# A change to a kernel

A Trainium2 kernel in raw Bass. Each change is traced through the code before it is run; then its result is given, and at the end why.

## The inputs

From the reference program:

~~~python
kernel_name = 'mk_prb_d1_jaxref_r4_c1c510'
~~~

The reference program's inputs, by name, type and shape:

~~~text
L0_attn_x: float32 [4, 512, 512]
L0_attn_ln1_g: float32 [512]
L0_attn_ln1_b: float32 [512]
L0_attn_ln2_g: float32 [512]
L0_attn_ln2_b: float32 [512]
L0_attn_tm_g: float32 [512]
L0_attn_tm_b: float32 [512]
L0_attn_time_decay: float32 [512]
L0_attn_time_first: float32 [512]
L0_attn_Wk: float32 [512, 512]
L0_attn_Wv: float32 [512, 512]
L0_attn_Wr: float32 [512, 512]
L0_attn_Wo: float32 [512, 512]
L0_attn_bo: float32 [512]
L0_attn_cm_g: float32 [512]
L0_attn_cm_b: float32 [512]
L0_attn_Wck: float32 [512, 2048]
L0_attn_Wcv: float32 [2048, 512]
L0_attn_Wcr: float32 [512, 512]
L0_ffn_Wq: float32 [512, 512]
L0_ffn_Wk: float32 [512, 512]
L0_ffn_Wv: float32 [512, 512]
L0_ffn_Wo: float32 [512, 512]
L0_ffn_w_ln1: float32 [512]
L0_ffn_w_ln2: float32 [512]
L0_ffn_Wr: float32 [8, 512]
L0_ffn_Wg: float32 [8, 1024, 512]
L0_ffn_Wu: float32 [8, 1024, 512]
L0_ffn_Wd: float32 [8, 512, 1024]
~~~

## The kernel

This version passes the check below. Parts that the changes do not touch are left out, as marked.

~~~python
from contextlib import ExitStack
import concourse.bass as bass
from concourse import mybir
F32 = mybir.dt.float32
F32R = mybir.dt.float32r
BF16 = mybir.dt.bfloat16
ALU = mybir.AluOpType
ACT = mybir.ActivationFunctionType
AX = mybir.AxisListType
P = 128
B, S, H = 4, 512, 512
TT = S // P
HC = H // P
HEADS, HD = 16, 32
# ... lines 15 to 22 left out
TILE = 256
# ... lines 24 to 38 left out
def time_mix_phase(nc, psum, ident, d):
    with ExitStack() as ctx:
        def sb(name, shape, dt=F32):
            return ctx.enter_context(nc.sbuf_tensor("tm_" + name, shape, dt))
        def sem(name):
            return ctx.enter_context(nc.semaphore("tm_" + name))
# ... lines 45 to 47 left out
        wo = sb("wo", [P, HC, H])
# ... lines 49 to 51 left out
        rows = sb("rows", [P, 4, H])
# ... lines 53 to 56 left out
        xn = sb("xn", [P, TT, H])
        t1 = sb("t1", [P, TT, H])
        t2 = sb("t2", [P, TT, H])
        xT = sb("xT", [P, HC, S + 2])
# ... lines 61 to 65 left out
        junk = sb("junk", [P, S])
# ... lines 67 to 73 left out
        spare = sb("spare", [P, 8])
        minus_half = sb("minus_half", [P, TT])
        const_in = sem("const_in")
# ... lines 77 to 79 left out
        consts_ready = sem("consts_ready")
# ... lines 81 to 95 left out
        v_done = sem("v_done")
# ... lines 97 to 109 left out
        tokens = "(j p) h -> p j h"
        block = ctx.enter_context(nc.Block())
        @block.sync
        def _(sp):
# ... lines 114 to 136 left out
        def _(pool):
# ... lines 138 to 169 left out
        def _(act):
# ... lines 171 to 218 left out
        def _(dve):
# ... lines 220 to 228 left out
            def moments(src, turn, eps):
                base = turn * 10
# ... lines 231 to 292 left out
        def _(pe):
            def turn(bank, base):
                for c in range(HC):
                    for j in range(TT):
                        t = pe.transpose(psum[bank + c][:, j * P:(j + 1) * P], t2[:, j, c * P:(c + 1) * P], ident)
                    t.then_inc(turned, 1)
# ... lines 299 to 341 left out
def channel_mix_phase(nc, psum, d, routing):
# ... lines 343 to 346 left out
    tokens = "(j p) h -> p j h"
    with ExitStack() as ctx:
        def sb(nm, shape, dt=F32):
            return ctx.enter_context(nc.sbuf_tensor("cm_" + nm, shape, dt))
        def sem(nm):
            return ctx.enter_context(nc.semaphore("cm_" + nm))
# ... lines 353 to 364 left out
        rows = sb("rows", [P, TT, H])
        spare = sb("spare", [P, 8])
# ... lines 367 to 388 left out
        def _(sp):
# ... lines 390 to 410 left out
        def _(pool):
# ... lines 412 to 428 left out
        def _(act):
# ... lines 430 to 444 left out
            def turn(it, last):
                for s in range(STEPS):
                    if s == 0:
                        split(1, it, it * STEPS)
                    if s == B and not last:
                        split(0, it + 1, it * STEPS + B)
                    if not (last and s == STEPS - 1):
                        up(it * STEPS + s + 1, s + 1)
# ... lines 453 to 458 left out
        def _(dve):
# ... lines 460 to 473 left out
            def product(g, s):
                for m in range(CK):
                    dve.wait_ge(relu_ready, g * CK + m + 1)
                    dve.wait_ge(a_lo_ready, g * CK + m + 1)
                    dve.scalar_tensor_tensor(a[:, m, :], up_bank[m][:, :], 0.0, relu[:, m, :],
                                             ALU.max, ALU.mult).then_inc(a_full, 1)
                for m in range(CK):
                    dve.wait_ge(a_hi_ready, g * CK + m + 1)
                    dve.tensor_tensor(a_lo[:, s % 2, m, :], a[:, m, :], a_hi[:, s % 2, m, :].bitcast(F32),
                                      ALU.subtract).then_inc(a_lo_ready, 1)
            def accumulate(g, s):
                for j in range(TT):
# ... lines 486 to 488 left out
                    dve.tensor_tensor(acc[:, t, :], y_bank[j][:, :], acc[:, t, :], ALU.add).then_inc(y_free, 1)
            def gate(b):
                dve.wait_ge(res_loaded, b * 32 + 32)
                dve.wait_ge(y_free, 4 * TT + TURNS * STEPS * TT - (B - 1 - b) * TT)
                for j in range(TT):
                    dve.tensor_tensor(rc[:, j, :], rc[:, j, :], acc[:, b * TT + j, :], ALU.mult).then_inc(gated, 1)
                for j in range(TT):
                    dve.wait_ge(gated, b * 2 * TT + j + 1)
                    dve.tensor_tensor(pre[:, j, :], pre[:, j, :], rc[:, j, :], ALU.add).then_inc(gated, 1)
            def turn(it, last):
                for s in range(STEPS):
                    if s == 0:
                        split(1, it)
                    if s == B and not last:
                        split(0, it + 1)
                    if not (last and s == STEPS - 1):
                        product(it * STEPS + s + 1, s + 1)
                    accumulate(it * STEPS + s, s)
                    if last and s > B:
                        gate(s - B - 1)
# ... lines 509 to 515 left out
        def _(pe):
# ... lines 517 to 539 left out
            def turn(it, last):
                for s in range(STEPS):
                    if not (last and s == STEPS - 1):
                        up(it * STEPS + s + 1, s + 1, it + (s + 1) // STEPS)
                    down(it * STEPS + s, s)
# ... lines 545 to 550 left out
class Router:
    def __init__(self, nc, ctx, rank_bank, total_bank, routing):
        def sb(nm, shape, dt=F32):
            return ctx.enter_context(nc.sbuf_tensor("rt_" + nm, shape, dt))
        def sem(nm):
            return ctx.enter_context(nc.semaphore("rt_" + nm))
# ... lines 557 to 561 left out
        self.before = sb("before", [P, P], BF16)
# ... lines 563 to 578 left out
        self.loaded = sem("loaded")
        self.consts = sem("consts")
        self.step = sem("step")
# ... lines 582 to 603 left out
    def on_dve(self, dve):
        steps = [0]
        def step(i):
            i.then_inc(self.step, 1)
            steps[0] += 1
            dve.wait_ge(self.step, steps[0])
        dve.wait_ge(self.loaded, 16)
# ... lines 611 to 614 left out
        dve.tensor_tensor(by_seq(self.member[:, :, :]), onehots[0], onehots[1], ALU.add).then_inc(self.member_ready, 1)
# ... lines 616 to 644 left out
def experts_phase(nc, psum, ident, routing, d):
# ... lines 646 to 653 left out
    with ExitStack() as ctx:
        def sb(nm, shape, dt=F32):
            return ctx.enter_context(nc.sbuf_tensor("ex_" + nm, shape, dt))
        def sem(nm):
            return ctx.enter_context(nc.semaphore("ex_" + nm))
# ... lines 659 to 670 left out
        spare = sb("spare", [P, 16])
# ... lines 672 to 695 left out
        rows = "(j p) h -> p j h"
# ... lines 697 to 701 left out
        def _(sp):
            def tile(n, p):
                sp.wait_ge(turned, n + 1)
                sp.dma_start(x_in[:, p, :, :],
                             d["tiles_in"][bass.ds(n * TILE, TILE), :].rearrange(rows, p=P)).then_inc(x_loaded[p], 16)
# ... lines 707 to 716 left out
        def _(pool):
            def low(g, s):
                for m in range(CK):
                    pool.wait_ge(a_hi_ready, g * CK + m + 1)
                    pool.tensor_tensor(a_lo[:, s % 2, m, :], a[:, m, :], a_hi[:, s % 2, m, :].bitcast(F32),
                                       ALU.subtract).then_inc(a_lo_ready, 1)
            def turn(it, last):
                for g, n, p, c in slots(it, last):
                    if not (last and c == C - 1):
                        low(g + 1, c + 1)
# ... lines 727 to 731 left out
        def _(act):
            def split_up(g, n, c):
                act.wait_ge(stage_in[c], n * 16 + 16)
                act.activation(w_hi[:, c % 2, UP], stage[:, c, UP], ACT.Copy).then_inc(wu_hi_ready, 1)
            def split_down(g, c):
                act.activation(w_hi[:, c % 2, DOWN], stage[:, c, DOWN], ACT.Copy).then_inc(wd_hi_ready, 1)
# ... lines 738 to 742 left out
            def up(g, s, first):
# ... lines 744 to 747 left out
                for m in range(CK):
# ... lines 749 to 751 left out
                    act.activation(a_hi[:, s % 2, m, :], a[:, m, :], ACT.Copy).then_inc(a_hi_ready, 1)
            def turn(it, last):
                for g, n, p, c in slots(it, last):
# ... lines 755 to 764 left out
                    if c == C - 1:
                        act.wait_ge(down_done, g + 2)
                        act.wait_ge(y_out[p], it * 16 + 16)
                        act.activation(y[:, p, 0, :], y_bank(p, 0)[:, :], ACT.Copy).then_inc(y_by_act, 1)
# ... lines 769 to 784 left out
        def _(dve):
            def low(dst, src, hi):
                return dve.tensor_tensor(dst, src, hi.bitcast(F32), ALU.subtract)
            def split_up(g, c):
                dve.wait_ge(wu_hi_ready, g + 1)
                low(w_lo[:, c % 2, UP], stage[:, c, UP], w_hi[:, c % 2, UP]).then_inc(wu_lo_ready, 1)
            def split_down(g, c):
                dve.wait_ge(wd_hi_ready, g + 1)
                low(w_lo[:, c % 2, DOWN], stage[:, c, DOWN], w_hi[:, c % 2, DOWN]).then_inc(wd_lo_ready, 1)
            def split_x(n, p):
                for k in range(HC):
                    dve.wait_ge(x_hi_ready, n * HC + (k // 2) * 2 + 2)
                    dve.scalar_tensor_tensor(x_lo[:, p, k, :], turn_bank[k // 2][:, k % 2 * TILE:(k % 2 + 1) * TILE],
                                             gain[:, V_W2, k:k + 1], x_hi[:, p, k, :].bitcast(F32),
                                             ALU.mult, ALU.subtract).then_inc(x_lo_ready, 1)
            def product(g):
                for m in range(CK):
                    dve.wait_ge(gate_ready, g * CK + m + 1)
                    dve.wait_ge(a_lo_ready, g * CK + m + 1)
                    dve.tensor_tensor(a[:, m, :], gate[:, m, :], up_bank[m][:, TILE:2 * TILE],
                                      ALU.mult).then_inc(a_full, 1)
            def turn(it, last):
                for g, n, p, c in slots(it, last):
                    if not (last and c >= C - 2):
                        split_up(g + 2, (c + 2) % C)
                    if not (last and c == C - 1):
                        split_down(g + 1, (c + 1) % C)
                    if c == 1 and not last:
                        split_x(n + 1, 1 - p)
                    if not (last and c == C - 1):
                        product(g + 1)
                    if c == C - 1:
                        dve.wait_ge(down_done, g + 2)
                        dve.wait_ge(y_out[p], it * 16 + 16)
                        dve.tensor_copy(y[:, p, 1, :], y_bank(p, 1)[:, :]).then_inc(y_by_dve, 1)
            for i, (sm, n) in enumerate(((down_done, 1), (wd_lo_ready, STAGES), (a_full, CK), (a_lo_ready, CK),
                                         (turned, 2), (y_by_act, 2), (y_by_dve, 2), (y_out[0], 16),
                                         (y_out[1], 16))):
                dve.memset(spare[:, i:i + 1], 0.0).then_inc(sm, n)
# ... lines 824 to 833 left out
        def _(pe):
            def turn_x(n, p, load, first):
# ... lines 836 to 838 left out
                for k in range(HC):
                    for j in range(TP):
                        at = k % 2 * TILE + j * P
# ... lines 842 to 869 left out
            def turn(it, last):
                for g, n, p, c in slots(it, last):
                    if c < C - 1:
                        up(g + 1, n, p, c + 1)
                    elif not last:
                        up(g + 1, n + 1, 1 - p, 0)
                    down(g, n, p, c)
                    if c == 1 and not last:
                        turn_x(n + 1, 1 - p, it + p, False)
# ... lines 879 to 883 left out
def combine_phase(nc, routing, d):
    slots, _, weights = routing
    tokens = "(j p) h -> p j h"
    with ExitStack() as ctx:
        def sb(nm, shape, dt=F32):
            return ctx.enter_context(nc.sbuf_tensor("co_" + nm, shape, dt))
        def sem(nm):
            return ctx.enter_context(nc.semaphore("co_" + nm))
# ... lines 892 to 899 left out
        def _(sp):
# ... lines 901 to 907 left out
        def _(pool):
# ... lines 909 to 916 left out
        def _(dve):
            for b in range(B):
                dve.wait_ge(pre_in, 16)
                dve.wait_ge(y_in[b], 16 * 2 * TT)
                for n in range(2):
                    for j in range(TT):
# ... lines 923 to 925 left out
                        dve.scalar_tensor_tensor(pre[:, t, :], y[:, t, n, :], weights[:, n, b, j:j + 1], pre[:, t, :],
                                                 ALU.mult, ALU.add).then_inc(added, 1)
def attention_phase(nc, psum, ident, ident_bf, causal, causal_t, d):
# ... lines 929 to 942 stand in the diff
        def shared(*tensors):
            with ExitStack() as shared_ctx:
                return [shared_ctx.enter_context(nc.sbuf_tensor("at_" + name, shape, dt)) for name, shape, dt in tensors]
        def sem(name):
            return ctx.enter_context(nc.semaphore("at_" + name))
        w_hi = sb("w_hi", [P, N_W, HC, H], F32R)
        w_lo = sb("w_lo", [P, N_W, HC, H], F32R)
# ... lines 950 to 972 stand in the diff
        mean_sq = sb("mean_sq", [P, 2, TT])
        rstd = sb("rstd", [P, 2, TT])
# ... lines 975 to 982 stand in the diff
        top = sb("top", [P, 2, TT])
        pick = sb("pick", [P, TT])
# ... lines 985 to 992 left out
        const_in = sem("const_in")
        w_in = sem("w_in")
        wo_hi_ready = sem("wo_hi_ready")
        wo_lo_ready = sem("wo_lo_ready")
        w_hi_ready = sem("w_hi_ready")
        w_lo_ready = sem("w_lo_ready")
        consts_ready = sem("consts_ready")
# ... lines 1000 to 1004 left out
        x_turned = sem("x_turned")
# ... lines 1006 to 1009 left out
        v_done = sem("v_done")
        q_hi_ready = sem("q_hi_ready")
        q_lo_ready = sem("q_lo_ready")
        k_hi_ready = sem("k_hi_ready")
        k_lo_ready = sem("k_lo_ready")
        v_hi_ready = sem("v_hi_ready")
        v_lo_ready = sem("v_lo_ready")
        q2_in = sem("q2_in")
        k2_in = sem("k2_in")
        scores_done = sem("scores_done")
# ... lines 1020 to 1022 left out
        max_in = sem("max_in")
        turned_scores_done = sem("turned_scores_done")
        exp_ready = sem("exp_ready")
# ... lines 1026 to 1034 stand in the diff
        proj_done = sem("proj_done")
        xp_ready = sem("xp_ready")
        pre_ready = sem("pre_ready")
        rows_turned = sem("rows_turned")
# ... lines 1039 to 1043 left out
        routes_ready = sem("routes_ready")
        x2_out = sem("x2_out")
        route_out = sem("route_out")
# ... lines 1047 to 1065 stand in the diff
                for n in range(2):
                    sp.wait_ge(max_rows_ready, b * 2 + n + 1)
                    sp.dma_start(
                        q2[STACK:STACK + 1, n * SETS:(n + 1) * SETS, :].bitcast(F32),
# ... lines 1070 to 1080 stand in the diff
                sp.wait_ge(routes_ready, b + 1)
                sp.dma_start(d["route"][b], routes[:, :]).then_inc(route_out, 16)
# ... lines 1083 to 1103 stand in the diff
            maxima(B - 1)
# ... lines 1105 to 1111 stand in the diff
        def _(pool):
            pool.memset(minus_half[:, :], -0.5).then_inc(consts_ready, 1)
# ... lines 1114 to 1124 stand in the diff
            def tail(b):
                inverse_root(1, b)
                pool.wait_ge(res_loaded, b * 32 + 32)
                pool.wait_ge(xp_ready, b * TT + TT)
                pool.tensor_tensor(base, base, xp, ALU.add).then_inc(pre_ready, 1)
# ... lines 1130 to 1135 left out
        def _(act):
# ... lines 1137 to 1142 left out
            def scaled(n, dst, src, b):
                act.wait_ge(rstd_ready[n], b + 1)
                for j in range(TT):
                    act.activation(dst[:, j, :], src[:, j, :], ACT.Copy,
                                   scale=rstd[:, n, j:j + 1]).then_inc(norm_ready[n], 1)
            def high(dst, bank, done, ready, b, gain=None):
                for c in range(HC):
                    act.wait_ge(done, b * HC + c + 1)
                    act.activation(dst[:, c, :], psum[bank + c][:, :], ACT.Copy,
                                   scale=1.0 if gain is None else vecs[:, gain, c:c + 1]).then_inc(ready, 1)
# ... lines 1153 to 1160 stand in the diff
                    act.wait_ge(max_in, b * 32 + 16)
                act.activation(max_rows[:, :], psum[bank][0:SETS, :], ACT.Copy,
                               scale=-1.0).then_inc(max_rows_ready, 1)
            def exps(b, i):
                act.wait_ge(turned_scores_done, b * HEADS + i + 1)
                if i:
                    act.wait_ge(p_lo_ready, b * HEADS + i)
                for n, (at, cols) in enumerate(PT_PARTS):
                    act.activation(p_full[:, at:at + cols], psum[3 + n][:, 0:cols], ACT.Exp,
                                   scale=QK_SCALE).then_inc(exp_ready, 1)
                act.wait_ge(exp_ready, (b * HEADS + i) * 3 + 3)
                if i >= 2:
                    act.wait_ge(heads_done, b * HEADS + i - 1)
                act.activation(p_hi[i % 2][:, :], p_full[:, :], ACT.Copy).then_inc(p_hi_ready, 1)
            def heads(b, more):
                for s in range(HEADS + LAG):
                    if s == 4 and more:
                        act.wait_ge(xn_loaded, b * 16 + 32)
                        act.wait_ge(k2_in, (b + 1) * 16 * 13)
                        squares(0, xn, junk, b + 1)
                    if s == SETS:
                        max_row(b, 0, 7)
                    if s == LAG - 1 and more:
                        scaled(0, xn, xn, b + 1)
                    if s == HEADS:
                        max_row(b, 1, 0)
# ... lines 1187 to 1197 stand in the diff
                act.wait_ge(gap_ready, b + 1)
                act.activation(odds[:, :], gap[:, :], ACT.Exp).then_inc(odds_ready, 1)
            act.wait_ge(xn_loaded, 16)
            squares(0, xn, junk1, 0)
            scaled(0, xn, xn, 0)
            act.wait_ge(w_in, 16)
# ... lines 1204 to 1228 stand in the diff
        @block.vector
        def _(dve):
            def mean(n, b):
                dve.wait_ge(sq_ready[n], b * TT + TT)
                dve.tensor_scalar(mean_sq[:, n, :], sq[:, n, :], 1.0 / H, RMS_EPS, ALU.mult,
                                  ALU.add).then_inc(mean_ready[n], 1)
            def low(dst, bank, hi, hi_ready, ready, b, gain=None):
                for c in range(HC):
                    dve.wait_ge(hi_ready, b * HC + c + 1)
                    if gain is None:
                        i = dve.tensor_tensor(dst[:, c, :], psum[bank + c][:, :], hi[:, c, :].bitcast(F32), ALU.subtract)
                    else:
                        i = dve.scalar_tensor_tensor(dst[:, c, :], psum[bank + c][:, :], vecs[:, gain, c:c + 1],
# ... lines 1242 to 1257 stand in the diff
                                      AX.X, ALU.max).then_inc(max_step, 1)
            def low_probs(b, i):
# ... lines 1260 to 1287 stand in the diff
                dve.wait_ge(res_loaded, b * 32 + 32)
                for j in range(TT):
                    dve.wait_ge(proj_done, b * TT + j + 1)
                    dve.tensor_tensor(xp[:, j, :], psum[4 + j][:, :], xp[:, j, :], ALU.add).then_inc(xp_ready, 1)
                mean(1, b)
            def per_tile(x):
                return x.unsqueeze(2).to_broadcast([P, TT, E])
            def routing(b):
                steps = [0]
                def step(i):
# ... lines 1298 to 1300 left out
                def one_hot(dst, src, n):
                    step(dve.tensor_reduce(top[:, n, :], src[:, :, :], AX.X, ALU.max))
# ... lines 1303 to 1309 left out
                step(dve.tensor_copy(logits[:, :, :], psum[4][:, 0:TT * E].rearrange("p (j e) -> p j e", e=E)))
                one_hot(first, logits, 0)
                step(dve.scalar_tensor_tensor(left[:, :, :], first, NEG, logits[:, :, :], ALU.mult, ALU.add))
                one_hot(second, left, 1)
                dve.tensor_tensor(gap[:, :], top[:, 1, :], top[:, 0, :], ALU.subtract).then_inc(gap_ready, 1)
                dve.wait_ge(odds_ready, b + 1)
                step(dve.tensor_scalar(odds1[:, :], odds[:, :], 1.0, None, ALU.add))
                step(dve.reciprocal(p1, odds1[:, :]))
                assert steps[0] == 14
                dve.tensor_tensor(p2, odds[:, :], p1, ALU.mult).then_inc(routes_ready, 1)
            mean(0, 0)
            for n in range(N_W):
                dve.wait_ge(w_hi_ready, n + 1)
# ... lines 1323 to 1347 stand in the diff
        def _(pe):
            def turn(src, bank, done):
                for c in range(HC):
                    for j in range(TT):
                        i = pe.transpose(psum[bank + c][:, j * P:(j + 1) * P], src[:, j, c * P:(c + 1) * P], ident)
                    i.then_inc(done, 1)
            def by_feature(n, bank, done):
                for m in range(HC):
                    for k in range(HC):
                        cols = slice(m * P, (m + 1) * P)
# ... lines 1358 to 1373 stand in the diff
                    pe.matmul(out[:, col:col + (j + 1) * P], lhsT=q2[0:STACK, i, j * P:(j + 1) * P],
                              rhs=k2[0:STACK, i, 0:(j + 1) * P], start=True, stop=False)
# ... lines 1376 to 1382 stand in the diff
                    pe.matmul(out[:, col:col + (TT - kt) * P], lhsT=k2[0:STACK + 1, i, kt * P:(kt + 1) * P],
                              rhs=q2[0:STACK + 1, i, kt * P:S], start=True, stop=False)
                    last = pe.matmul(out[:, col:col + P], lhsT=ident_bf, rhs=causal_t, start=False, stop=True)
                last.then_inc(turned_scores_done, 1)
            def turn_maxima(n, bank):
# ... lines 1388 to 1410 stand in the diff
                    if s < HEADS:
                        before = s - 2 if s <= LAG else s - 1
                        if before >= 0:
                            pe.wait_ge(max_step, (b * HEADS + before + 1) * TT)
                        scores(s, 3 * (s % 2) if s < LAG else 0)
                    if s == SETS:
                        pe.wait_ge(max_step, (b * HEADS + SETS) * TT)
                        turn_maxima(0, 7)
                    if s == HEADS:
                        pe.wait_ge(max_step, (b * HEADS + HEADS) * TT)
                        turn_maxima(1, 0)
                    i = s - LAG
                    if 0 <= i < HEADS:
                        if i % SETS == 0:
                            pe.wait_ge(max_in, b * 32 + (i // SETS + 1) * 16)
                        if i == 0:
                            pe.wait_ge(max_step, (b * HEADS + LAG) * TT)
# ... lines 1428 to 1441 stand in the diff
            def k(b):
                pe.wait_ge(q_lo_ready, b * HC + HC)
                by_feature(1, 0, k_done)
# ... lines 1445 to 1487 stand in the diff
        cleared = ctx.enter_context(nc.semaphore("c_cleared"))
        zeros = ctx.enter_context(nc.sbuf_tensor("c_zeros", [P, TILE * H // P], F32))
        block = ctx.enter_context(nc.Block())
        @block.gpsimd
        def _(pool):
# ... lines 1493 to 1498 left out
            for m in (ident, ident_bf):
                pool.affine_select(out=m[:, :], in_=m[:, :], compare_op=ALU.not_equal, fill=1.0, base=0,
# ... lines 1501 to 1510 left out
def build(nc, d):
# ... lines 1512 to 1516 left out
    with ExitStack() as ctx:
        psum = [ctx.enter_context(nc.psum_tensor(f"bank{n}", [P, 512], F32)) for n in range(8)]
# ... lines 1519 to 1522 left out
        routing = (ctx.enter_context(nc.sbuf_tensor("slots", [P, 2, B, TT], mybir.dt.int32)),
# ... lines 1524 to 1550 left out
        "w_at": np.stack([in_tiles(g["ffn_" + n].T) for n in ("Wq", "Wk", "Wv", "Wo")]),
# ... lines 1552 to 1567 left out
~~~

## The check

Each version is built for the chip and then run in the instruction-level simulator with its race detector on. The run must end, and the outputs must be finite and agree with the reference within bounds. A version can fail by a data race, a semaphore race, a deadlock, NaN or inf, wrong values, a read of memory that it has not written, or a refusal by the build. The simulator fills memory that was never written with NaN and refuses most reads of bytes that still belong to an earlier tile.

## Change 1, to the kernel above

~~~diff
--- before.py
+++ after.py
@@ -929,14 +929,18 @@
     N_W = 3
     LAG = 10
     SETS = HEADS // 2
-    VW = 2 * HD + 2
+    PAIR = 2 * HD
+    PAIRS = HEADS // 2
+    V_HI_COLS, V_HI_STEP, V_HI_TILE = 7 * HD, 4 * HD, 3 * HD
+    V_LO_COLS, V_LO_STEP, V_LO_TILE = 3 * HD, 2 * HD, HD
     S_AT = {3: (0, 0), 2: (1, 0), 0: (1, 3 * P), 1: (2, 0)}
     PT_AT = {0: (0, 0), 1: (1, 0), 3: (1, 3 * P), 2: (2, 0)}
     PT_PARTS = ((0, 512), (512, 512), (1024, 256))
     PT_COLS = 512 + 512 + 256
     STACK = 3 * HD
-    def head(i):
-        return i % HC * 4 + i // HC
+    def stack(n):
+        half, c, place = n // 8, n % 8 // 2, n % 2
+        return c, half, place, (half * 2 + place) * HC + c
     with ExitStack() as ctx:
         def sb(name, shape, dt=F32):
             return ctx.enter_context(nc.sbuf_tensor("at_" + name, shape, dt))
@@ -950,23 +954,26 @@
         wr = sb("wr", [P, HC, E])
         vecs = sb("vecs", [P, 8, HC])
         prefer = sb("prefer", [P, E])
-        wo = sb("wo", [P, HC * H])
         ones = sb("ones", [HEADS * TT, P])
-        xn = sb("xn", [P, TT, H])
-        t = sb("t", [P, TT, H])
+        o, = shared(("o", [P, HC, S], F32))
         x_hi = sb("x_hi", [P, HC, S], F32R)
+        xn, = shared(("xn", [P, TT, H], F32))
         x_lo = sb("x_lo", [P, HC, S], F32R)
         q2 = sb("q2", [P, HEADS, S], F32R)
-        v2 = sb("v2", [P, TT, HEADS, VW], F32R)
-        xp, base, junk1, xT = (x[:, :, :] for x in shared(
-            ("xp", [P, TT, H], F32), ("base", [P, TT, H], F32), ("junk1", [P, TT, H], F32), ("xT", [P, HC, S], F32)))
+        v_hi = sb("v_hi", [P, TT * PAIRS, V_HI_COLS], F32R)
+        v_lo = sb("v_lo", [P, TT * PAIRS, V_LO_COLS], F32R)
+        xp, base, wo, xT = (x[:, :, :] for x in shared(
+            ("xp", [P, TT, H], F32), ("base", [P, TT, H], F32), ("wo", [P, HC, H], F32), ("xT", [P, HC, S], F32)))
+        junk1, rows = xT, wo
         k2 = sb("k2", [P, HEADS, S], F32R)
         o_hi, o_lo, wo_hi, wo_lo = (q2[:, n * HC:(n + 1) * HC, :] for n in range(4))
         w_stage, = shared(("w_stage", [P, N_W, HC * H], F32))
-        p_full, p_hi0, p_hi1, p_lo0, p_lo1, max_rows, junk = shared(
+        p_full, p_hi0, p_hi1, p_lo0, p_lo1, max_rows, scrap = shared(
             ("p_full", [P, PT_COLS], F32), ("p_hi0", [P, PT_COLS], F32R), ("p_hi1", [P, PT_COLS], F32R),
             ("p_lo0", [P, PT_COLS], F32R), ("p_lo1", [P, PT_COLS], F32R), ("max_rows", [SETS, S], F32R),
-            ("junk", [P, TT, H], BF16))
+            ("scrap", [P, TT * H // 2], F32))
+        junk = scrap[:, :].bitcast(BF16).rearrange("p (j h) -> p j h", j=TT)
+        sums_rec = scrap[:, 0:S]
         p_hi, p_lo = (p_hi0, p_hi1), (p_lo0, p_lo1)
         q_hi, q_lo, k_hi, k_lo = (sb(n, [P, HC, S], F32R) for n in ("q_hi", "q_lo", "k_hi", "k_lo"))
         sq = sb("sq", [P, 2, TT])
@@ -975,8 +982,6 @@
         spare = sb("spare", [P, 8])
         minus_half = sb("minus_half", [P, TT])
         row_max = sb("row_max", [P, TT, HEADS])
-        row_rec = sb("row_rec", [P, 2, TT])
-        halves_sum = sb("halves_sum", [P, 2, TT, HD])
         logits = sb("logits", [P, TT, E])
         left = sb("left", [P, TT, E])
         hit = sb("hit", [P, TT, E])
@@ -1026,9 +1031,9 @@
         p_hi_ready = sem("p_hi_ready")
         p_lo_ready = sem("p_lo_ready")
         heads_done = sem("heads_done")
-        out_step = sem("out_step")
+        rec_ready = sem("rec_ready")
         o_ready = sem("o_ready")
-        o_turned = sem("o_turned")
+        wo_in = sem("wo_in")
         o_hi_ready = sem("o_hi_ready")
         o_lo_ready = sem("o_lo_ready")
         res_loaded = sem("res_loaded")
@@ -1047,19 +1052,23 @@
         pre_out = sem("pre_out")
         tokens = "(j p) h -> p j h"
         block = ctx.enter_context(nc.Block())
+        def value_columns(values, step, j, place):
+            return values[:, j * PAIRS:(j + 1) * PAIRS, place * step:place * step + HD]
+        def value_products(j, place):
+            return psum[j][:, :].rearrange("p (pair place n) -> p pair place n", place=2, n=HD)[:, :, place, :]
         @block.sync
         def _(sp):
             def load_x(b):
                 sp.dma_start(xn[:, :, :], d["xn"][b].rearrange(tokens, p=P)).then_inc(xn_loaded, 16)
-            def stack(dst, halves, loaded):
+            def stack_halves(dst, halves, loaded):
                 for g, half in enumerate(halves):
                     for n in range(4):
                         sp.dma_start(dst[g * HD:(g + 1) * HD, n * HC:(n + 1) * HC, :].bitcast(F32),
                                      half[n * HD:(n + 1) * HD, :, :].bitcast(F32)).then_inc(loaded, 16)
             def stack_q():
-                stack(q2, (q_hi, q_hi, q_lo), q2_in)
+                stack_halves(q2, (q_hi, q_hi, q_lo), q2_in)
             def stack_k():
-                stack(k2, (k_hi, k_lo, k_hi), k2_in)
+                stack_halves(k2, (k_hi, k_lo, k_hi), k2_in)
                 sp.dma_start(k2[STACK:STACK + 1, :, :].bitcast(F32),
                              ones[:, :]).then_inc(k2_in, 16)
             def maxima(b):
@@ -1070,11 +1079,12 @@
                         max_rows[:, :].bitcast(F32)).then_inc(max_in, 16)
             def residual(b):
                 sp.wait_ge(turned_scores_done, b * HEADS + HEADS)
+                sp.dma_start(wo, d["w_at"][N_W].rearrange("p (k n) -> p k n", k=HC)).then_inc(wo_in, 16)
                 sp.dma_start(xp, d["xn"][b].rearrange(tokens, p=P)).then_inc(res_loaded, 16)
                 sp.dma_start(base, d["base"][b].rearrange(tokens, p=P)).then_inc(res_loaded, 16)
             def rows_out(b):
                 sp.wait_ge(norm_ready[1], b * TT + TT)
-                sp.dma_start(d["x2"][b].rearrange(tokens, p=P), t[:, :, :]).then_inc(x2_out, 16)
+                sp.dma_start(d["x2"][b].rearrange(tokens, p=P), rows).then_inc(x2_out, 16)
                 sp.wait_ge(pre_ready, b + 1)
                 sp.dma_start(d["pre"][b].rearrange(tokens, p=P), base).then_inc(pre_out, 16)
             def route_rows_out(b):
@@ -1083,21 +1093,20 @@
             load_x(0)
             sp.dma_start(vecs[:, :, :], d["vecs"]).then_inc(const_in, 16)
             sp.dma_start(w_stage[:, :, :], d["w_at"][0:N_W].rearrange("n p m -> p n m")).then_inc(w_in, 16)
-            sp.dma_start(wo[:, :], d["w_at"][N_W]).then_inc(const_in, 16)
             sp.dma_start(wr[:, :, :], d["w_r"]).then_inc(const_in, 16)
-            sp.wait_ge(consts_ready, 5)
+            sp.wait_ge(consts_ready, 7)
             sp.wait_ge(q_lo_ready, HC)
             stack_q()
             sp.wait_ge(k_lo_ready, HC)
             stack_k()
             with sp.Fori(0, B - 1) as b:
-                sp.wait_ge(x_turned, b * HC + HC)
+                sp.wait_ge(v_done, b * TT + TT)
                 load_x(b + 1)
                 maxima(b)
                 residual(b)
-                sp.wait_ge(proj_done, b * TT + TT)
+                rows_out(b)
+                sp.wait_ge(q_lo_ready, b * HC + 2 * HC)
                 stack_q()
-                rows_out(b)
                 sp.wait_ge(logits_done, b + 1)
                 stack_k()
                 route_rows_out(b)
@@ -1105,7 +1114,7 @@
             residual(B - 1)
             rows_out(B - 1)
             route_rows_out(B - 1)
-            sp.wait_ge(x2_out, 16 * (B + 1))
+            sp.wait_ge(x2_out, 16 * B)
             sp.wait_ge(pre_out, 16 * B)
             sp.wait_ge(route_out, 16 * (B + 1))
         @block.gpsimd
@@ -1114,11 +1123,13 @@
             pool.iota(prefer[:, :], [[-1, E]], base=E, channel_multiplier=0,
                       allow_small_or_imprecise_dtypes=True).then_inc(consts_ready, 1)
             pool.memset(ones[:, :], 1.0).then_inc(consts_ready, 1)
-            for n in range(2):
-                pool.memset(v2[:, n * 2:n * 2 + 2, :, 2 * HD:VW].bitcast(F32), 1.0).then_inc(consts_ready, 1)
-            pool.memset(spare[:, 0:1], 0.0).then_inc(x2_out, 16)
+            for values in (v_hi, v_lo):
+                pool.memset(values[:, :, :].bitcast(F32), 0.0).then_inc(consts_ready, 1)
+            pool.wait_ge(consts_ready, 5)
+            for place in range(2):
+                at = 2 * HD + place * V_HI_STEP
+                pool.memset(v_hi[:, :, at:at + HD].bitcast(F32), 1.0).then_inc(consts_ready, 1)
             pool.memset(spare[:, 2:3], 0.0).then_inc(route_out, 16)
-            pool.wait_ge(consts_ready, 5)
             def inverse_root(n, b):
                 pool.wait_ge(mean_ready[n], b + 1)
                 pool.tensor_tensor(rstd[:, n, :], mean_sq[:, n, :], minus_half[:, :], ALU.pow).then_inc(rstd_ready[n], 1)
@@ -1153,8 +1164,9 @@
             def high_v(b):
                 for j in range(TT):
                     act.wait_ge(v_done, b * TT + j + 1)
-                    act.activation(v2[:, j, :, HD:2 * HD], psum[j][:, :].rearrange("p (h n) -> p h n", n=HD),
-                                   ACT.Copy).then_inc(v_hi_ready, 1)
+                    for place in range(2):
+                        act.activation(value_columns(v_hi, V_HI_STEP, j, place), value_products(j, place),
+                                       ACT.Copy).then_inc(v_hi_ready, 1)
             def max_row(b, n, bank):
                 act.wait_ge(max_turned, b * 2 + n + 1)
                 if n:
@@ -1187,11 +1199,16 @@
                     if s >= LAG:
                         exps(b, s - LAG)
             def high_wo(b):
-                act.wait_ge(turned_scores_done, b * HEADS + HEADS)
-                act.activation(wo_hi.rearrange("p k n -> p (k n)"), wo[:, :], ACT.Copy).then_inc(wo_hi_ready, 1)
+                act.wait_ge(wo_in, b * 16 + 16)
+                for k in range(HC):
+                    act.activation(wo_hi[:, k, :], wo[:, k, :], ACT.Copy).then_inc(wo_hi_ready, 1)
+            def high_o(b):
+                act.wait_ge(o_ready, b * HEADS // 2 + HEADS // 2)
+                for c in range(HC):
+                    act.activation(o_hi[:, c, :], o[:, c, :], ACT.Copy).then_inc(o_hi_ready, 1)
             def residual(b):
                 squares(1, xp, junk1, b)
-                scaled(1, t, xp, b)
+                scaled(1, rows, xp, b)
             def turned_rows(b):
                 high(xT, 4, rows_turned, xT_ready, b, V_W2)
             def route_odds(b):
@@ -1204,25 +1221,26 @@
             for n in range(N_W):
                 act.activation(w_hi[:, n, :, :].rearrange("p k n -> p (k n)"), w_stage[:, n, :],
                                ACT.Copy).then_inc(w_hi_ready, 1)
-            act.wait_ge(const_in, 48)
+            act.wait_ge(const_in, 32)
             high(x_hi, 0, x_turned, x_hi_ready, 0, V_W1)
             high(q_hi, 0, q_done, q_hi_ready, 0)
             high(k_hi, 0, k_done, k_hi_ready, 0)
             high_v(0)
             with act.Fori(0, B - 1) as b:
                 heads(b, True)
+                high_wo(b)
+                high_o(b)
+                act.wait_ge(o_lo_ready, b * HC + HC)
                 high(x_hi, 0, x_turned, x_hi_ready, b + 1, V_W1)
-                high_wo(b)
-                high(o_hi, 4, o_turned, o_hi_ready, b)
+                residual(b)
                 high(q_hi, 0, q_done, q_hi_ready, b + 1)
-                residual(b)
+                turned_rows(b)
                 high(k_hi, 0, k_done, k_hi_ready, b + 1)
-                turned_rows(b)
                 route_odds(b)
                 high_v(b + 1)
             heads(B - 1, False)
             high_wo(B - 1)
-            high(o_hi, 4, o_turned, o_hi_ready, B - 1)
+            high_o(B - 1)
             residual(B - 1)
             turned_rows(B - 1)
             route_odds(B - 1)
@@ -1242,16 +1260,25 @@
                                                      hi[:, c, :].bitcast(F32), ALU.mult, ALU.subtract)
                     i.then_inc(ready, 1)
             def low_wo(b):
-                dve.wait_ge(wo_hi_ready, b + 1)
-                dve.tensor_tensor(wo_lo.rearrange("p k n -> p (k n)"), wo[:, :],
-                                  wo_hi.rearrange("p k n -> p (k n)").bitcast(F32), ALU.subtract).then_inc(wo_lo_ready, 1)
+                for k in range(HC):
+                    dve.wait_ge(wo_hi_ready, b * HC + k + 1)
+                    dve.tensor_tensor(wo_lo[:, k, :], wo[:, k, :], wo_hi[:, k, :].bitcast(F32),
+                                      ALU.subtract).then_inc(wo_lo_ready, 1)
+            def low_o(b):
+                for c in range(HC):
+                    dve.wait_ge(o_hi_ready, b * HC + c + 1)
+                    dve.tensor_tensor(o_lo[:, c, :], o[:, c, :], o_hi[:, c, :].bitcast(F32),
+                                      ALU.subtract).then_inc(o_lo_ready, 1)
             def low_v(b):
                 for j in range(TT):
-                    dve.wait_ge(v_hi_ready, b * TT + j + 1)
-                    dve.tensor_tensor(v2[:, j, :, 0:HD], psum[j][:, :].rearrange("p (h n) -> p h n", n=HD),
-                                      v2[:, j, :, HD:2 * HD].bitcast(F32), ALU.subtract).then_inc(v_lo_ready, 1)
-            def maxima(b, i, bank0):
-                dve.wait_ge(scores_done, b * HEADS + i + 1)
+                    for place in range(2):
+                        dve.wait_ge(v_hi_ready, b * 2 * TT + j * 2 + place + 1)
+                        dve.tensor_tensor(value_columns(v_lo, V_LO_STEP, j, place), value_products(j, place),
+                                          value_columns(v_hi, V_HI_STEP, j, place).bitcast(F32),
+                                          ALU.subtract).then_inc(v_lo_ready, 1)
+            def maxima(b, n, bank0):
+                dve.wait_ge(scores_done, b * HEADS + n + 1)
+                i = stack(n)[3]
                 for j in range(TT):
                     bank, col = S_AT[j]
                     dve.tensor_reduce(row_max[:, j, i:i + 1], psum[bank0 + bank][:, col:col + (j + 1) * P],
@@ -1260,28 +1287,24 @@
                 dve.wait_ge(p_hi_ready, b * HEADS + i + 1)
                 dve.tensor_tensor(p_lo[i % 2][:, :], p_full[:, :], p_hi[i % 2][:, :].bitcast(F32),
                                   ALU.subtract).then_inc(p_lo_ready, 1)
-            def output(b, i):
-                dve.wait_ge(heads_done, b * HEADS + i + 1)
-                if i == 0:
-                    dve.wait_ge(x2_out, b * 16 + 16)
-                o = psum[6 + i % 2][:, 0:TT * VW].rearrange("p (j n) -> p j n", n=VW)
-                dve.reciprocal(row_rec[:, i % 2, :], o[:, :, 2 * HD]).then_inc(out_step, 1)
-                dve.tensor_copy(halves_sum[:, i % 2, :, :], o[:, :, 0:HD]).then_inc(out_step, 1)
-                dve.wait_ge(out_step, (b * HEADS + i) * 3 + 2)
-                dve.tensor_tensor(halves_sum[:, i % 2, :, :], o[:, :, HD:2 * HD], halves_sum[:, i % 2, :, :],
-                                  ALU.add).then_inc(out_step, 1)
-                dve.wait_ge(out_step, (b * HEADS + i) * 3 + 3)
-                h = head(i)
-                dve.tensor_tensor(t[:, :, h * HD:(h + 1) * HD], halves_sum[:, i % 2, :, :],
-                                  row_rec[:, i % 2, :].unsqueeze(2).to_broadcast([P, TT, HD]), ALU.mult).then_inc(o_ready, 1)
+            def output(b, n):
+                c, half, _, _ = stack(2 * n)
+                own, products, sums = slice(half * PAIR, (half + 1) * PAIR), slice(0, PAIR), slice(PAIR, 2 * PAIR)
+                dve.wait_ge(heads_done, b * HEADS + 2 * n + 2)
+                if n:
+                    dve.wait_ge(o_ready, b * HEADS // 2 + n)
+                dve.reciprocal(sums_rec[products, :], psum[6 + n % 2][sums, :]).then_inc(rec_ready, 1)
+                dve.wait_ge(rec_ready, b * HEADS // 2 + n + 1)
+                dve.tensor_tensor(o[own, c, :], psum[6 + n % 2][products, :], sums_rec[products, :],
+                                  ALU.mult).then_inc(o_ready, 1)
             def heads(b, more):
                 for s in range(HEADS + LAG + 2):
                     if s < HEADS:
                         maxima(b, s, 3 * (s % 2) if s < LAG else 0)
                     if s == LAG - 4 and more:
                         mean(0, b + 1)
-                    if s >= LAG + 2:
-                        output(b, s - LAG - 2)
+                    if s >= LAG + 3 and (s - LAG) % 2:
+                        output(b, (s - LAG - 3) // 2)
                     if LAG <= s < HEADS + LAG:
                         low_probs(b, s - LAG)
             def residual(b):
@@ -1323,25 +1346,27 @@
                 dve.tensor_tensor(w_lo[:, n, :, :].rearrange("p k n -> p (k n)"), w_stage[:, n, :],
                                   w_hi[:, n, :, :].rearrange("p k n -> p (k n)").bitcast(F32),
                                   ALU.subtract).then_inc(w_lo_ready, 1)
-            dve.wait_ge(consts_ready, 5)
-            dve.wait_ge(const_in, 48)
+            dve.wait_ge(consts_ready, 7)
+            dve.wait_ge(const_in, 32)
+            dve.wait_ge(x_turned, HC)
             low(x_lo, 0, x_hi, x_hi_ready, x_lo_ready, 0, V_W1)
             low(q_lo, 0, q_hi, q_hi_ready, q_lo_ready, 0)
             low(k_lo, 0, k_hi, k_hi_ready, k_lo_ready, 0)
             low_v(0)
             with dve.Fori(0, B - 1) as b:
                 heads(b, True)
+                low_wo(b)
+                low_o(b)
+                dve.wait_ge(x_turned, b * HC + 2 * HC)
                 low(x_lo, 0, x_hi, x_hi_ready, x_lo_ready, b + 1, V_W1)
-                low_wo(b)
-                low(o_lo, 4, o_hi, o_hi_ready, o_lo_ready, b)
+                residual(b)
                 low(q_lo, 0, q_hi, q_hi_ready, q_lo_ready, b + 1)
-                residual(b)
                 low(k_lo, 0, k_hi, k_hi_ready, k_lo_ready, b + 1)
                 routing(b)
                 low_v(b + 1)
             heads(B - 1, False)
             low_wo(B - 1)
-            low(o_lo, 4, o_hi, o_hi_ready, o_lo_ready, B - 1)
+            low_o(B - 1)
             residual(B - 1)
             routing(B - 1)
         @block.tensor
@@ -1358,16 +1383,15 @@
                         last = mm3(pe, psum[bank + m][:, :], w_hi[:, n, k, cols], w_lo[:, n, k, cols],
                                    x_hi[:, k, :], x_lo[:, k, :], k == 0, k == HC - 1)
                     last.then_inc(done, 1)
-            def by_token(hi, lo, wh, wl, bank, done, wait_last=None):
-                for j in range(TT):
-                    if j == TT - 1 and wait_last is not None:
-                        pe.wait_ge(*wait_last)
+            def by_token(hi, lo, wh, wl, bank, done):
+                for j in range(TT):
                     for k in range(HC):
                         cols = slice(j * P, (j + 1) * P)
                         last = mm3(pe, psum[bank + j][:, :], hi[:, k, cols], lo[:, k, cols],
                                    wh[:, k, :], wl[:, k, :], k == 0, k == HC - 1)
                     last.then_inc(done, 1)
-            def scores(i, bank0):
+            def scores(n, bank0):
+                i = stack(n)[3]
                 for j in (3, 2, 0, 1):
                     bank, col = S_AT[j]
                     out = psum[bank0 + bank]
@@ -1376,7 +1400,8 @@
                     last = pe.matmul(out[:, col + j * P:col + (j + 1) * P], lhsT=ident_bf, rhs=causal,
                                      start=False, stop=True)
                 last.then_inc(scores_done, 1)
-            def turned_scores(i):
+            def turned_scores(n):
+                i = stack(n)[3]
                 for kt in range(TT):
                     bank, col = PT_AT[kt]
                     out = psum[3 + bank]
@@ -1388,23 +1413,26 @@
                 for j in range(TT):
                     i = pe.transpose(psum[bank][0:SETS, j * P:(j + 1) * P], row_max[:, j, n * SETS:(n + 1) * SETS], ident)
                 i.then_inc(max_turned, 1)
-            def head_output(b, i):
-                pe.wait_ge(p_lo_ready, b * HEADS + i + 1)
-                if i >= 2:
-                    pe.wait_ge(o_ready, b * HEADS + i - 1)
-                h = head(i)
-                for j in range(TT):
-                    out = psum[6 + i % 2]
-                    for kt in range(j + 1):
-                        bank, col = PT_AT[kt]
-                        at = bank * S + col + (j - kt) * P
-                        pe.matmul(out[:, j * VW:(j + 1) * VW], lhsT=p_hi[i % 2][:, at:at + P],
-                                  rhs=v2[:, kt, h, :], start=(kt == 0), stop=False)
-                        last = pe.matmul(out[:, j * VW + HD:(j + 1) * VW], lhsT=p_lo[i % 2][:, at:at + P],
-                                         rhs=v2[:, kt, h, HD:VW], start=False, stop=(kt == j))
+            def head_output(b, n):
+                c, half, place, _ = stack(n)
+                pe.wait_ge(p_lo_ready, b * HEADS + n + 1)
+                if n >= 4 and place == 0:
+                    pe.wait_ge(o_ready, b * HEADS // 2 + n // 2 - 1)
+                out = psum[6 + n // 2 % 2]
+                for kt in range(TT):
+                    bank, col = PT_AT[kt]
+                    at = slice(bank * S + col, bank * S + col + (TT - kt) * P)
+                    queries = slice(kt * P, S)
+                    pair = kt * PAIRS + c * 2 + half
+                    high = v_hi[:, pair, place * V_HI_TILE:place * V_HI_TILE + 2 * PAIR]
+                    low = v_lo[:, pair, place * V_LO_TILE:place * V_LO_TILE + PAIR]
+                    pe.matmul(out[:, queries], lhsT=high, rhs=p_hi[n % 2][:, at], start=(place == 0 and kt == 0), stop=False)
+                    pe.matmul(out[:, queries], lhsT=high, rhs=p_lo[n % 2][:, at], start=False, stop=False)
+                    last = pe.matmul(out[0:PAIR, queries], lhsT=low, rhs=p_hi[n % 2][:, at],
+                                     start=False, stop=(place == 1 and kt == TT - 1))
                 last.then_inc(heads_done, 1)
-            def heads(b):
-                pe.wait_ge(v_lo_ready, b * TT + TT)
+            def heads(b, more):
+                pe.wait_ge(v_lo_ready, b * 2 * TT + 2 * TT)
                 pe.wait_ge(q2_in, (b + 1) * 16 * 12)
                 pe.wait_ge(k2_in, (b + 1) * 16 * 13)
                 for s in range(HEADS + LAG + 1):
@@ -1428,14 +1456,14 @@
                         else:
                             pe.wait_ge(exp_ready, (b * HEADS + i) * 3)
                         turned_scores(i)
+                    if i == HEADS and more:
+                        pe.wait_ge(exp_ready, (b * HEADS + HEADS) * 3)
+                        prepare(b + 1)
                     if i >= 1:
                         head_output(b, i - 1)
             def prepare(b):
                 pe.wait_ge(norm_ready[0], b * TT + TT)
                 turn(xn, 0, x_turned)
-            def outputs(b):
-                pe.wait_ge(o_ready, b * HEADS + HEADS)
-                turn(t, 4, o_turned)
             def q(b):
                 pe.wait_ge(x_lo_ready, b * HC + HC)
                 by_feature(0, 0, q_done)
@@ -1445,43 +1473,42 @@
             def v(b):
                 pe.wait_ge(k_lo_ready, b * HC + HC)
                 by_token(x_hi, x_lo, w_hi[:, 2, :, :], w_lo[:, 2, :, :], 0, v_done)
-            def project(b, more):
-                pe.wait_ge(wo_lo_ready, b + 1)
+            def project(b):
+                pe.wait_ge(wo_lo_ready, b * HC + HC)
                 pe.wait_ge(o_lo_ready, b * HC + HC)
-                by_token(o_hi, o_lo, wo_hi, wo_lo, 4, proj_done,
-                         (q_lo_ready, b * HC + 2 * HC) if more else None)
-            def rows(b, more):
+                by_token(o_hi, o_lo, wo_hi, wo_lo, 4, proj_done)
+            def turn_rows(b):
                 pe.wait_ge(norm_ready[1], b * TT + TT)
-                turn(t, 4, rows_turned)
+                turn(rows, 4, rows_turned)
+            def experts_logits(b, more):
                 pe.wait_ge(xT_ready, b * HC + HC)
                 for j in range(TT):
                     if j == TT - 1 and more:
                         pe.wait_ge(k_lo_ready, b * HC + 2 * HC)
                         pe.wait_ge(pre_out, b * 16 + 16)
+                        pe.wait_ge(x2_out, b * 16 + 16)
                     for c in range(HC):
                         i = pe.matmul(psum[4][:, j * E:(j + 1) * E], lhsT=xT[:, c, j * P:(j + 1) * P],
                                       rhs=wr[:, c, :], start=(c == 0), stop=(c == HC - 1))
                 i.then_inc(logits_done, 1)
             prepare(0)
             pe.wait_ge(w_lo_ready, N_W)
-            pe.wait_ge(const_in, 48)
+            pe.wait_ge(const_in, 32)
             q(0)
             k(0)
             v(0)
             with pe.Fori(0, B - 1) as b:
-                heads(b)
-                pe.wait_ge(exp_ready, (b * HEADS + HEADS) * 3)
-                prepare(b + 1)
-                outputs(b)
+                heads(b, True)
+                project(b)
                 q(b + 1)
-                project(b, True)
+                turn_rows(b)
                 k(b + 1)
-                rows(b, True)
+                experts_logits(b, True)
                 v(b + 1)
-            heads(B - 1)
-            outputs(B - 1)
-            project(B - 1, False)
-            rows(B - 1, False)
+            heads(B - 1, False)
+            project(B - 1)
+            turn_rows(B - 1)
+            experts_logits(B - 1, False)
 def constants(nc, ident, ident_bf, causal, causal_t, d):
     with ExitStack() as ctx:
         filled = ctx.enter_context(nc.semaphore("c_filled"))
~~~

### Trace

1. Hunks in order.
- Constants: `VW` becomes `PAIR`=64, `PAIRS`=8, `V_HI_COLS`=224, `V_LO_COLS`=96; `stack(n)` replaces `head`.
- Allocation: `wo`, `t`, `v2` go. `o` and `xn` become `shared`, each followed by `x_hi` and `x_lo`. `wo` joins the group under `k2`; `junk1`=`xT`, `rows`=`wo`; `junk` and `sums_rec` view `scrap`.
- `row_rec`, `halves_sum` go; semaphores `rec_ready`, `wo_in` replace `out_step`, `o_turned`.
- SP: `wo` loaded per batch; `load_x` waits on `v_done`; `stack_q` waits on `q_lo_ready`.
- Pool: new memsets, `consts_ready` reaches 7, the `x2_out` seed goes.
- ACT and DVE: `high_v`, `high_wo`, `high_o`, `low_wo`, `low_o`, `low_v`, `output`, new loop orders.
- PE: `head_output` transposed, `prepare` inside `heads`, `outputs` removed, new loop order.

2. Aliases. `shared` frees its tensors on return. The diff's pairing suggests the next allocation reuses the bytes: `o` with `x_hi`, `xn` with `x_lo` (8 KiB each), and the four-tensor group with `k2` (32 KiB). `w_stage` (24576 bytes) lies under `p_full` to `lo1` (25600). Both readings are tested below.

3. Space per partition. Removed: `wo`, `xn`, `t` at 8192 each, `v2` 4·16·66·4=16896, 1056 small, total 42528. Added: `v_hi` 32·224·4=28672, `v_lo` 12288, total 40960. The phase shrinks, or grows about 15 KiB if `o` and `xn` were not aliased.

4. `xn` over `x_lo`. `load_x(b+1)` waits `v_done >= b*4+4`, and `v(b)` is the last reader of `x_lo`. `low(x_lo)` follows `dve.wait_ge(x_turned, b*HC+2*HC)`, 8 for b=0, so all transposes of `xn` have completed. The prologue has `x_turned >= 4`.

5. `o` over `x_hi`. `output` follows `heads_done`, long after `v(b)`. `high(x_hi, b+1)` follows `act.wait_ge(o_lo_ready, b*HC+HC)`. That covers `low_o`, and through `o_hi_ready` also `high_o`. The next `output` follows `v(b+1)` through PE.

6. The `k2` group. The `wo` load follows `turned_scores_done >= 16(b+1)`. `scaled(1, rows, ...)` overwrites `wo` after `rstd_ready[1]`, which comes through `mean(1)`, `proj_done`, and `project`'s wait on `wo_lo_ready >= 4b+4`. So `low_wo` and `high_wo` have both finished. `stack_k` waits `logits_done`, whose last tile waits `k_lo_ready`, `pre_out` and `x2_out >= b*16+16`. With the seed removed, 16 means `rows_out(0)` has landed, and the final count is 16·4. `squares(1, xp, junk1)` writes `xT` after `k2` is dead. `turned_rows` rewrites it behind `rows_turned`, which depends on `sq_ready[1]`.

7. The `q2` views. `high_wo` writes `wo_hi` after `wo_in`, hence after the last turned score. Does `stack_q` overwrite `o_hi` and `wo_lo` while `project(b)` reads them? `rows_out(b)` first waits `norm_ready[1] >= 4b+4`, which descends from `proj_done` = 4b+4. `q_lo_ready >= 4b+8` then covers its sources.

8. `scrap`. `junk` is written at ACT s=4, ending in `sq_ready[0]`. DVE `mean(0)` at s=6 waits on it before the first `output` at s=13. The next batch's `squares` follows `high_o`'s wait `o_ready >= 8b+8`. Between pairs, `o_ready >= 8b+n` guards `sums_rec`. Is `o_ready` counted right? s=13,15,…,27 gives n=0…7, eight increments per batch; `b * HEADS // 2` is 8b.

9. Constants. Pool increments: three, two zero memsets, a wait for 5, then two ones memsets, giving 7. All come from one engine. `const_in` has two DMAs (`vecs`, `wr`), 32. `high_v(0)` writes `v_hi` columns 0:32 and 128:160 with no wait of its own. Is it ordered after the memsets? It waits `v_done`, from `v(0)`, from `k_lo_ready`, which DVE raises after `consts_ready >= 7`.

10. Layout. Place 0: `v_hi` columns 0:128 are [V0, 0, ones, 0]. Place 1: columns 96:224 are [0, V1, 0, ones], with ones at 192:224. Output partitions 0:64 hold the two products and 64:128 the two sums. For `v_lo`, place 0 takes 0:64 = [lo0, 0] and place 1 takes 32:96 = [0, lo1], with lo1 written at 64. `stack` gives i=(2·half+place)·4+c, which in `q2` is feature block c·128+(2·half+place)·32. The token-major pair is c·2+half, features pair·64+place·32, the same number. `o[own, c]` puts them on partitions half·64+place·32. For n=0…7, i covers 0…7 (0,4,1,5,…), and n=8…15 covers 8…15, so `turn_maxima` and `max_in` still match.

11. PSUM flags. The first matmul has `start=True` over 128 partitions and all 512 columns; every later one accumulates. The Trainium skill, "PSUM — Partial Sum Buffer", says the first flag clears the bank's bits and a write sets them for its columns. Sums use `p_hi`+`p_lo` and are positive. Zero columns multiply finite probabilities.

12. Banks 6/7. Pair m uses 6+m%2. For n=4, `o_ready >= 1` frees bank 6; for n=14, `o_ready >= 6` frees bank 7 from pair 5. DVE reads pair m while PE writes pair m+1 in the other bank. `turn_maxima(0, 7)` sits at s=8. ACT reads it before `max_in`, which PE waits on at i=0. Pair 0 of the next batch follows `experts_logits` and `turned_rows` reads by `xT_ready`.

13. `prepare(b+1)` writes banks 0–3 at i=16. Bank 3 is guarded by `exp_ready >= 48(b+1)`. Bank 0 was read by `max_row(b, 1, 0)`, covered by `max_in` at i=8. Banks 1 and 2 are covered by `max_step` = 64 at s=16. `project(b)` writes banks 4–7 after `o_lo_ready`, hence after all outputs. `q(b+1)` waits `x_lo_ready`. `turn_rows` follows `xp_ready` reads by way of `mean(1)`; the middle of that chain is in `squares`, which is left out. `k` waits `q_lo_ready` and `v` waits `k_lo_ready`.

14. Bank sharing in `high_v`/`low_v`. Before the change, one ACT read of `psum[j]` was followed by one DVE read. Now ACT issues place 0 (`v_hi_ready` = 1) and then place 1 of `psum[0]` with no wait. DVE place 0 waits `b*2*TT + j*2 + place + 1` = 1 and reads `psum[0]`. Does anything hold DVE until ACT's place 1 read ends, at value 2? No printed line does, for any j or b. Two engines read one bank on all 128 partitions at disjoint columns. The Trainium skill, "PSUM — Partial Sum Buffer", states that a ScalarE read with a VectorE read on one bank and quadrant collides, disjoint columns included. In the prologue DVE is idle after `low(k_lo)`, so it starts exactly as ACT begins place 1. The added `x_turned` waits do not reach this place. This is an unordered bank conflict, first at `psum[0]`, b=0.

15. Remaining places. Deadlock: DVE `output` at s=13 needs `heads_done >= 2`, which needs `p_lo_ready` 2 from s=11. ACT `residual` needs `project`, whose inputs come earlier on ACT and DVE. No cycle appears. Legality: `output` has one PSUM input and one SBUF input, shifted by 64 partitions. F32R `lhsT` of 64 columns at partition 0 breaks no printed rule; the Trainium skill does not say more.

16. Weighing. Aliases, counts and layout close. The conflict of step 14 is unordered on every schedule and is met in the prologue, before the new `output` code runs. A build refusal over the partition shift is possible but has no shown ground. The forecast is a PSUM bank conflict between ACT's second `high_v` read and DVE's first `low_v` read.

Verdict before the run: it fails with a data race (chance of passing: 30 in 100).

### Result

The version failed with a data race.

~~~text
PsumBankConflict: PSUM bank conflict (core 0): DVE READ(bank0) and the earlier Activation READ(bank0) both use PSUM bank 0, partitions 0-31, and nothing orders them: the earlier instruction is Activation instruction #196 and engine DVE is only synchronized with Activation instructions through #195.
Prior Instruction I-1164 : ACT Activation out=[dt.float32r@at_v_hi_set+128:[[7168, 128], [224, 8], [1, 32]]] in=[dt.float32@bank0_set+32:[[512, 128], [64, 8], [1, 32]], 0, 1, 0] func=ActivationFunctionType.Copy  update:S[at_v_hi_ready]++1
Current Instruction I-1735 : DVE TensorTensor wait:S[at_v_hi_ready]>=1 out=[dt.float32r@at_v_lo_set:[[3072, 128], [96, 8], [1, 32]]] in=[dt.float32@bank0_set:[[512, 128], [64, 8], [1, 32]], dt.float32@at_v_hi_set:[[7168, 128], [224, 8], [1, 32]]] op=AluOpType.subtract  update:S[at_v_lo_ready]++1
~~~

## Why change 1 failed

Another version passed the same check. Against the failing version:

~~~diff
--- before.py
+++ after.py
@@ -1271,8 +1271,8 @@
                                       ALU.subtract).then_inc(o_lo_ready, 1)
             def low_v(b):
                 for j in range(TT):
+                    dve.wait_ge(v_hi_ready, b * 2 * TT + j * 2 + 2)
                     for place in range(2):
-                        dve.wait_ge(v_hi_ready, b * 2 * TT + j * 2 + place + 1)
                         dve.tensor_tensor(value_columns(v_lo, V_LO_STEP, j, place), value_products(j, place),
                                           value_columns(v_hi, V_HI_STEP, j, place).bitcast(F32),
                                           ALU.subtract).then_inc(v_lo_ready, 1)
@@ -1427,9 +1427,9 @@
                     high = v_hi[:, pair, place * V_HI_TILE:place * V_HI_TILE + 2 * PAIR]
                     low = v_lo[:, pair, place * V_LO_TILE:place * V_LO_TILE + PAIR]
                     pe.matmul(out[:, queries], lhsT=high, rhs=p_hi[n % 2][:, at], start=(place == 0 and kt == 0), stop=False)
-                    pe.matmul(out[:, queries], lhsT=high, rhs=p_lo[n % 2][:, at], start=False, stop=False)
-                    last = pe.matmul(out[0:PAIR, queries], lhsT=low, rhs=p_hi[n % 2][:, at],
-                                     start=False, stop=(place == 1 and kt == TT - 1))
+                    pe.matmul(out[0:PAIR, queries], lhsT=low, rhs=p_hi[n % 2][:, at], start=False, stop=False)
+                    last = pe.matmul(out[:, queries], lhsT=high, rhs=p_lo[n % 2][:, at], start=False,
+                                     stop=(place == 1 and kt == TT - 1))
                 last.then_inc(heads_done, 1)
             def heads(b, more):
                 pe.wait_ge(v_lo_ready, b * 2 * TT + 2 * TT)
~~~

The change splits each `high_v` tile into two ScalarE reads of `psum[j]`, one per `place`, each raising `v_hi_ready` by 1. `low_v` waits `dve.wait_ge(v_hi_ready, b * 2 * TT + j * 2 + place + 1)`. For b=0, j=0, place 0 that is 1, the wait printed on I-1735. The first ScalarE read meets it, so VectorE reads bank 0 (columns 0:32 of each 64) while I-1164, the place 1 read (`bank0_set+32`, written to `at_v_hi_set+128`), is unordered: VectorE is synchronized through #195 and I-1164 is #196.

The deciding rule is in the Trainium skill, "PSUM — Partial Sum Buffer": two engines on one bank and quadrant at once collide, read against read and disjoint columns included. The message agrees. In the passing kernel each bank had one ScalarE read, and `dve.wait_ge(v_hi_ready, b * TT + j + 1)` covered it.

The repair moves the wait above the `place` loop as `b * 2 * TT + j * 2 + 2`, which is 2 for the first tile. Both ScalarE reads of bank j then finish before VectorE starts, while ScalarE moves to another bank. That is a cure. The passing version also differs in `head_output`, where the matmul with `stop` now covers all 128 partitions instead of `out[0:PAIR, queries]`; those lines write banks 6 and 7 and have no part in this message, and no run shows whether the old order would have failed later. A chip would be harmed when the reads overlap (not run): the page reports `PSUM_COLLISION`, status 1004, and mostly wrong data for colliding readers.

The trace in hindsight. Step 14 decided it, with the message's pair, bank and wait value 1. In steps 12 and 13, three are stated for b=0 only: step 12's "`o_ready >= 1`" is 8b+1 and its "`o_ready >= 6`" is 8b+6, and step 13's "`max_step` = 64 at s=16" is the wait `(b * HEADS + HEADS) * TT`, 64(b+1). Steps 2, 4 and 5 rested on a guess about which tensors `shared` aliases. Steps 6, 8 and 13 rested on `squares`, which is left out. The build accepted the partition-shifted `output` of step 15, and the passing version keeps it, so that doubt is settled for the checker, not for the chip. The trace named no second fault; step 11 checked where the group starts but not which partitions its `stop` covers, the other place that the passing version changed.

To carry over. When a change splits one engine's read of a PSUM bank into several instructions that each increment a semaphore, check that another engine's wait before touching that bank counts the last of them, even where the columns are disjoint and both only read.
